# A change to a kernel

A Trainium2 kernel in raw Bass. Each change is traced through the code before it is run; then its result is given, and at the end why.

## The inputs

From the reference program:

~~~python
kernel_name = 'mk_cond_seq_d1_seqx_r4_3995c1'
~~~

The reference program's inputs, by name, type and shape:

~~~text
x: float32 [8, 512, 256]
cond_2048: float32 [8, 512]
mask_BxS_ff1: float32 [8, 512]
L0_cond_norm_w: float32 [256]
L0_cond_norm_b: float32 [256]
L0_cond_q_w: float32 [256, 256]
L0_cond_q_b: float32 [256]
L0_cond_k_w: float32 [256, 256]
L0_cond_k_b: float32 [256]
L0_cond_v_w: float32 [256, 256]
L0_cond_v_b: float32 [256]
L0_cond_emb_w: float32 [512, 512]
L0_cond_emb_b: float32 [512]
L0_cond_sb_norm_w: float32 [256]
L0_cond_sb_norm_b: float32 [256]
L0_cond_out_w: float32 [256, 256]
L0_cond_out_b: float32 [256]
~~~

## The kernel

This version passes the check below. Parts that the changes do not touch are left out, as marked.

~~~python
from contextlib import ExitStack
import concourse.bass as bass
from concourse import mybir
F32 = mybir.dt.float32
BF16 = mybir.dt.bfloat16
ALU = mybir.AluOpType
ACT = mybir.ActivationFunctionType
AXIS_X = mybir.AxisListType.X
P = 128
B, T, D = 8, 512, 256
HEADS = 16
HD = D // HEADS
TE = 512
EPS = 1e-5
MASKED = 1000000.0
CH = T // P
KD = D // P
KE = TE // P
GH = 4
NG = HEADS // GH
GC = GH * HD
STEPS = NG * CH
UNITS = STEPS * GH
MAX_LEAD = 7
P_SLOTS = 4
ST_BANKS = 2
MX_BANKS = 3
JOB_BANKS = 2
PARTS = 3
ROWS_PROD = 6 * HD
ROWS_MASK = ROWS_PROD + PARTS
ROWS_ALL = ROWS_MASK + 2
VW = 32
TWO_ONES = 1.0 + 0x3F80 / 2 ** 23
MID, END = range(2)
JOBS = [
# ... lines 37 to 42 left out
def jobs_at(step, place):
    return [n for n, j in enumerate(JOBS) if j[:2] == (step, place)]
def bank_of(unit, banks):
    return unit % banks if unit < UNITS - 1 else 1
def bank_before(unit, banks):
    return next(v for v in range(unit - 1, unit - UNITS, -1) if bank_of(v % UNITS, banks) == bank_of(unit, banks))
def exists(batch):
    return not isinstance(batch, int) or 0 <= batch < B
def job_exists(kind, i, db, b):
    if kind == "cturn" and i == NG:
        return exists(b + 1)
    return exists(b + db)
def wait(engine, semaphore, count):
    if not isinstance(count, int) or count > 0:
        engine.wait_ge(semaphore, count)
def wait_apart(engine, met, semaphore, count):
    if not isinstance(count, int):
        engine.wait_ge(met, 1)
    wait(engine, semaphore, count)
def attention_layer(nc, x, cond, mask, norm_w, norm_b, q_w, q_b, k_w, k_b, v_w, v_b,
                    emb_w, emb_b, sb_w, sb_b, out_w, out_b, out):
    with ExitStack() as ctx:
        def sb(name, shape, dt=F32):
            return ctx.enter_context(nc.sbuf_tensor(name, shape, dt))
        def psum(name, shape, dt=F32):
            return ctx.enter_context(nc.psum_tensor(name, shape, dt))
        def sem(name):
            return ctx.enter_context(nc.semaphore(name))
        w_qk = sb("w_qk", [P, KD, NG, 2 * GC])
        w_v = sb("w_v", [P, KD, D])
        w_o = sb("w_o", [P, KD, D])
        w_e = sb("w_e", [P, KE, 2 * D])
        nw_col = sb("nw_col", [P, KD])
        nb_col = sb("nb_col", [P, KD])
        nb_wide = sb("nb_wide", [P, KD, P])
        sbw_col = sb("sbw_col", [P, KD])
        sbb_col = sb("sbb_col", [P, KD])
        eb_col = sb("eb_col", [P, 2 * KD])
        qkb_col = sb("qkb_col", [P, NG])
        vb_row = sb("vb_row", [P, D])
        ob_row = sb("ob_row", [P, D])
        ident = sb("ident", [P, P])
        exponent = sb("exponent", [P, CH])
        cond_in = sb("cond_in", [B, TE])
        cond_tanh = sb("cond_tanh", [B, TE])
        cond_silu = sb("cond_silu", [B, TE])
        cond_t = sb("cond_t", [P, KE, B])
        emb_t = sb("emb_t", [P, 2 * KD, B])
        mod_a = sb("mod_a", [P, 2, KD, B])
        mod_b = sb("mod_b", [P, 2, KD, B])
        mod_now = sb("mod_now", [P, 4, KD])
        mask_in = sb("mask_in", [B, T])
        mask_bias = sb("mask_bias", [B, T])
        mask_rest = sb("mask_rest", [B, 2, T])
        mask_parts = sb("mask_parts", [B, PARTS, T], BF16)
        mask_col = sb("mask_col", [P, CH, B])
# ... lines 99 to 107 left out
        x_norm_t = sb("x_norm_t", [P, KD, T])
# ... lines 109 to 111 left out
        q_rows = sb("q_rows", [P, NG, GH, T], BF16)
        k_rows = sb("k_rows", [P, NG, GH, T], BF16)
# ... lines 114 to 128 left out
        h_tanh = sb("h_tanh", [P, KD, T])
        h_lin = sb("h_lin", [P, KD, T])
# ... lines 131 to 133 left out
        st_ps = [psum(f"st_ps{i}", [P, T]) for i in range(ST_BANKS)]
        mx_ps = [psum(f"mx_ps{i}", [P, T]) for i in range(MX_BANKS)]
        pv_ps = psum("pv_ps", [P, T])
        job_ps = [psum(f"job_ps{i}", [P, T]) for i in range(JOB_BANKS)]
        qk_dram = nc.dram_tensor("qk_dram", (NG, PARTS, HD, 2 * GH, T), BF16, kind="Internal").ap()
        mask_dram = nc.dram_tensor("mask_dram", (B, PARTS, T), BF16, kind="Internal").ap()
        x_loaded = sem("x_loaded")
        res_loaded = sem("res_loaded")
        cond_loaded = sem("cond_loaded")
        mask_loaded = sem("mask_loaded")
        weights_loaded = sem("weights_loaded")
        mask_saved = sem("mask_saved")
        parts_saved = [sem(f"parts_saved{i}") for i in range(PARTS)]
        rows_filled = [sem(f"rows_filled{i}") for i in range(NG)]
        max_filled = [sem(f"max_filled{i}") for i in range(NG)]
        out_saved = sem("out_saved")
        consts_ready = sem("consts_ready")
        q_preset = sem("q_preset")
        k_preset = sem("k_preset")
        wide_ready = sem("wide_ready")
        tanh_ready = sem("tanh_ready")
        bias_summed = sem("bias_summed")
        mask_turned = sem("mask_turned")
        silu_ready = sem("silu_ready")
        cond_turned = sem("cond_turned")
        cond_ready = sem("cond_ready")
        emb_ready = sem("emb_ready")
        emb_loaded = sem("emb_loaded")
        scaled = sem("scaled")
        maskp_ready = sem("maskp_ready")
        setup_chain = sem("setup_chain")
        pool_chain = sem("pool_chain")
        split_chain = sem("split_chain")
        setup_done = sem("setup_done")
# ... lines 168 to 178 left out
        xt_ready = sem("xt_ready")
# ... lines 180 to 186 left out
        x_stat_ready = sem("x_stat_ready")
        x_rstd_ready = sem("x_rstd_ready")
        x_norm_ready = sem("x_norm_ready")
# ... lines 190 to 193 left out
        mod_ready = sem("mod_ready")
# ... lines 195 to 200 left out
        def batch_of(view, batch):
            return view[bass.ds(batch, 1)].rearrange("a p c f -> (a p) c f")
        def emptied(kind, i, batch):
            if kind == "proj":
                return part0_ready, NG * batch + i + 1
            if kind == "yturn":
                return y_ready, NG * batch + i + 1
            if kind == "cturn":
                return max_split, NG * batch + i + 1
            of = {"xturn": xt_ready, "vproj": v_plain_ready, "hturn": h_lin_ready, "outp": out_ready}[kind]
            return of, 2 * batch + i + 1
# ... lines 212 to 220 left out
        def run(engine, body, stop=B - 1):
            for b in (-1, 0, 1):
                body(b)
            with engine.Fori(2, stop) as b:
                body(b)
            for b in range(stop, B + 1):
                body(b)
        block = ctx.enter_context(nc.Block())
        @block.tensor
        def _(pe):
            pe.wait_ge(weights_loaded, WEIGHT_DMAS * 16)
            pe.wait_ge(wide_ready, 1)
            for g in range(NG):
                for k in range(KD):
                    pe.matmul(st_ps[0][:, g:g + 1], w_qk[:, k, g, :], nb_col[:, k:k + 1],
                              start=(k == 0), stop=(k == KD - 1))
            for k in range(KD):
                mm = pe.matmul(st_ps[1][:, 0:D], nb_wide[:, k, :], w_v[:, k, :], start=(k == 0), stop=(k == KD - 1))
            mm.then_inc(bias_summed, 1)
            pe.wait_ge(scaled, 1)
            def embedding():
                pe.wait_ge(mask_loaded, 16)
                for c in range(CH):
                    mm = pe.transpose(mx_ps[1][:, c * B:(c + 1) * B], mask_in[:, c * P:(c + 1) * P], ident[0:B, 0:B])
                mm.then_inc(mask_turned, 1)
                pe.wait_ge(silu_ready, 1)
                for k in range(KE):
                    mm = pe.transpose(st_ps[1][:, k * B:(k + 1) * B], cond_silu[:, k * P:(k + 1) * P],
                                      ident[0:B, 0:B])
                mm.then_inc(cond_turned, 1)
                pe.wait_ge(cond_ready, 1)
                pe.wait_ge(emb_loaded, EMB_DMAS * 16)
                for m in range(2 * KD):
                    for k in range(KE):
                        mm = pe.matmul(mx_ps[0][:, m * B:(m + 1) * B], w_e[:, k, m * P:(m + 1) * P], cond_t[:, k, :],
                                       start=(k == 0), stop=(k == KE - 1))
                mm.then_inc(emb_ready, 1)
                pe.wait_ge(setup_done, 1)
            def max_unit(b, t, h):
                ahead = t + MAX_LEAD
                mb, step = (b, ahead) if ahead < STEPS else (b + 1, ahead - STEPS)
                if not exists(mb):
                    return
                g, c = step // CH, step % CH
                if c == 0 and h == 0:
                    pe.wait_ge(rows_filled[g], ROW_DMAS * 16 * (mb + 1))
                u = GH * step + h
                wait(pe, max_done, UNITS * mb + bank_before(u, MX_BANKS) + 1)
                pe.matmul(mx_ps[bank_of(u, MX_BANKS)][:, :], q_rows[0:ROWS_MASK, g, h, c * P:(c + 1) * P],
                          k_rows[0:ROWS_MASK, g, h, :], start=True, stop=True).then_inc(max_ready, 1)
            def st_unit(b, t, h):
                if not exists(b):
                    return
                g, c = t // CH, t % CH
                if c == 0 and h == 0:
                    pe.wait_ge(max_filled[g], 2 * 16 * (b + 1))
                u = GH * t + h
                wait(pe, exp_done, UNITS * b + bank_before(u, ST_BANKS) + 1)
                pe.matmul(st_ps[bank_of(u, ST_BANKS)][:, :], k_rows[0:ROWS_ALL, g, h, c * P:(c + 1) * P],
                          q_rows[0:ROWS_ALL, g, h, :], start=True, stop=True).then_inc(st_ready, 1)
            def pv_step(b, t):
                b, t = (b, t - 1) if t else (b - 1, STEPS - 1)
# ... lines 283 to 289 left out
                for h in range(GH):
                    mm = pe.matmul(pv_ps[VW * h:VW * (h + 1), :], v_rows[:, c, g * GH + h, :], probs[:, t % P_SLOTS, h, :],
                                   start=(c == 0), stop=(c == CH - 1), tile_position=(0, VW * h), skip_group_check=True)
                mm.then_inc(pv_done, 1)
            def job(at, b):
                _, _, kind, i, db = JOBS[at]
                if not job_exists(kind, i, db, b):
                    return
                ps, d = job_ps[at % JOB_BANKS], b + db
                freed = bank_freed(at, b)
                if freed:
                    wait(pe, *freed)
                if kind == "proj":
                    pe.wait_ge(xt_ready, KD * (d + 1))
                    for k in range(KD):
                        mm = pe.matmul(ps[:, :], w_qk[:, k, i, :], x_norm_t[:, k, :], start=(k == 0), stop=(k == KD - 1))
                elif kind == "vproj":
                    pe.wait_ge(xt_ready, KD * (d + 1))
                    for c in range(2):
                        tok = (2 * i + c) * P
                        for k in range(KD):
                            mm = pe.matmul(ps[:, c * D:(c + 1) * D], x_norm_t[:, k, tok:tok + P], w_v[:, k, :],
                                           start=(k == 0), stop=(k == KD - 1))
                elif kind == "xturn":
                    pe.wait_ge(x_norm_ready, CH * (d + 1))
                    for c in range(CH):
                        mm = pe.transpose(ps[:, c * P:(c + 1) * P], x_norm[:, c, i * P:(i + 1) * P], ident[:, :])
                elif kind == "cturn":
                    pe.wait_ge(max_done, GH * CH * (NG * d + i + 1))
                    mm = pe.transpose(ps[0:GH * CH, 0:P], negmax[:, i % 2, :], ident[:, :])
                elif kind == "yturn":
                    pe.wait_ge(yt_ready, NG * d + i + 1)
                    for c in range(CH):
                        mm = pe.transpose(ps[:, c * P:(c + 1) * P], y_t[:, c * P:(c + 1) * P], ident[:, :])
                elif kind == "hturn":
                    pe.wait_ge(y_norm_ready, CH * (d + 1))
                    for c in range(CH):
                        mm = pe.transpose(ps[:, c * P:(c + 1) * P], y_norm[:, c, i * P:(i + 1) * P], ident[:, :])
                else:
                    pe.wait_ge(h_ready, KD * (d + 1))
                    for c in range(2):
                        tok = (2 * i + c) * P
                        for k in range(KD):
                            mm = pe.matmul(ps[:, c * D:(c + 1) * D], h_t[:, k, tok:tok + P], w_o[:, k, :],
                                           start=(k == 0), stop=(k == KD - 1))
                mm.then_inc(turned[kind], 1)
            def body(b):
                for t in range(STEPS):
# ... lines 338 to 343 left out
                        st_unit(b, t, h)
                    for n in jobs_at(t, END):
                        job(n, b)
                    if t == 6 and isinstance(b, int) and b == -1:
                        embedding()
            run(pe, body)
        @block.scalar
        def _(act):
            act.wait_ge(cond_loaded, 16)
            act.activation(cond_tanh[:, :], cond_in[:, :], ACT.Tanh, scale=0.5).then_inc(tanh_ready, 1)
            act.wait_ge(scaled, 1)
            def exp_unit(b, t, h):
                if not exists(b):
                    return
                u = GH * t + h
                if h == 0:
                    wait(act, pv_done, STEPS * b + t - P_SLOTS + 1)
                act.wait_ge(st_ready, UNITS * b + u + 1)
                act.activation(probs[:, t % P_SLOTS, h, :], st_ps[bank_of(u, ST_BANKS)][:, :], ACT.Exp).then_inc(exp_done, 1)
            def read_job(at, b, half):
                _, _, kind, i, db = JOBS[at]
# ... lines 365 to 367 left out
                if kind == "proj" and half == 1:
                    wait(act, parts_saved[0], 16 * (NG * d + i))
                    act.activation(qk_parts[:, 0, :], ps[:, :], ACT.Identity,
                                   bias=qkb_col[:, i:i + 1]).then_inc(part0_ready, 1)
                elif kind == "hturn" and half == 1:
                    act.activation(h_lin[:, i, :], ps[:, :], ACT.Identity, bias=mod_now[:, 2, i:i + 1],
                                   scale=mod_now[:, 0, i:i + 1]).then_inc(h_lin_ready, 1)
                elif half == 1:
                    return
                elif kind == "proj":
                    act.wait_ge(turned["proj"], NG * d + i + 1)
                    wait(act, rest_ready, NG * d + i)
                    act.activation(qk_full[:, :], ps[:, :], ACT.Identity, bias=qkb_col[:, i:i + 1])
                elif kind == "xturn":
                    act.wait_ge(turned["xturn"], KD * d + i + 1)
                    wait(act, turned["proj"], NG * d)
                    act.copy(x_norm_t[:, i, :], ps[:, :]).then_inc(xt_ready, 1)
                elif kind == "vproj":
                    act.wait_ge(turned["vproj"], 2 * d + i + 1)
                    wait(act, v_biased_ready, NG * d)
                    act.copy(v_plain[:, 2 * i:2 * i + 2, :], ps[:, :].rearrange("p (c f) -> p c f", f=D)
                             ).then_inc(v_plain_ready, 1)
                elif kind == "hturn":
                    act.wait_ge(turned["hturn"], KD * d + i + 1)
                    act.wait_ge(mod_ready, d + 1)
                    wait(act, h_ready, KD * d)
                    act.activation(h_tanh[:, i, :], ps[:, :], ACT.Tanh, bias=mod_now[:, 3, i:i + 1],
                                   scale=mod_now[:, 1, i:i + 1])
                elif kind == "cturn":
                    g = i % NG
                    act.wait_ge(max_split, NG * d + i + 1)
                    for part in range(2):
                        act.dma_start(
# ... lines 401 to 403 left out
            def yt_copy(b, t):
                n = t // CH - 1
                b, g = (b, n) if n >= 0 else (b - 1, NG - 1)
                if not exists(b):
                    return
                act.wait_ge(pv_done, STEPS * b + CH * (g + 1))
                wait(act, turned["yturn"], NG * b + g)
                act.copy(y_t[:, :], pv_ps[:, :]).then_inc(yt_ready, 1)
            def body(b):
                for t in range(STEPS):
# ... lines 414 to 428 left out
            run(act, body)
        @block.vector
        def _(dve):
            dve.memset(k_rows[ROWS_PROD:P, :, :, :].bitcast(F32), TWO_ONES).then_inc(k_preset, 1)
            def scale_weights():
                dve.wait_ge(weights_loaded, WEIGHT_DMAS * 16)
                dve.wait_ge(bias_summed, 1)
                dve.tensor_tensor(qkb_col[:, :], qkb_col[:, :], st_ps[0][:, 0:NG], ALU.add)
                dve.tensor_tensor(vb_row[:, :], vb_row[:, :], st_ps[1][:, 0:D], ALU.add)
                for k in range(KD):
                    dve.tensor_scalar(w_qk[:, k, :, :], w_qk[:, k, :, :], nw_col[:, k:k + 1], None, ALU.mult)
                    dve.tensor_scalar(w_v[:, k, :], w_v[:, k, :], nw_col[:, k:k + 1], None, ALU.mult)
                dve.tensor_scalar(w_o[:, :, :], w_o[:, :, :], 0.5, None, ALU.mult).then_inc(scaled, 1)
            def mask_rows():
                dve.wait_ge(mask_loaded, 16)
                dve.tensor_scalar(mask_bias[:, :], mask_in[:, :], -1.0, MASKED, ALU.add, ALU.mult).then_inc(setup_chain, 1)
                dve.wait_ge(setup_chain, 1)
                dve.tensor_copy(mask_parts[:, 0, :], mask_bias[:, :]).then_inc(setup_chain, 1)
                dve.wait_ge(setup_chain, 2)
                dve.tensor_tensor(mask_rest[:, 0, :], mask_bias[:, :], mask_parts[:, 0, :], ALU.subtract).then_inc(setup_chain, 1)
                dve.wait_ge(setup_chain, 3)
                dve.tensor_copy(mask_parts[:, 1, :], mask_rest[:, 0, :]).then_inc(setup_chain, 1)
                dve.wait_ge(setup_chain, 4)
                dve.tensor_tensor(mask_rest[:, 1, :], mask_rest[:, 0, :], mask_parts[:, 1, :], ALU.subtract).then_inc(setup_chain, 1)
                dve.wait_ge(setup_chain, 5)
                dve.tensor_copy(mask_parts[:, 2, :], mask_rest[:, 1, :]).then_inc(maskp_ready, 1)
                dve.wait_ge(tanh_ready, 1)
                dve.scalar_tensor_tensor(cond_tanh[:, :], cond_tanh[:, :], 1.0, cond_in[:, :], ALU.add, ALU.mult
                                         ).then_inc(setup_chain, 1)
                dve.wait_ge(setup_chain, 6)
                dve.tensor_scalar(cond_silu[:, :], cond_tanh[:, :], 0.5, None, ALU.mult).then_inc(silu_ready, 1)
            def embedding():
                dve.wait_ge(mask_turned, 1)
                dve.tensor_copy(mask_col[:, :, :], mx_ps[1][:, 0:CH * B].rearrange("p (c b) -> p c b", b=B))
                dve.wait_ge(cond_turned, 1)
                dve.tensor_copy(cond_t[:, :, :], st_ps[1][:, 0:KE * B].rearrange("p (k b) -> p k b", b=B)).then_inc(cond_ready, 1)
                dve.wait_ge(emb_ready, 1)
                for m in range(2 * KD):
                    dve.tensor_scalar(emb_t[:, m, :], mx_ps[0][:, m * B:(m + 1) * B], eb_col[:, m:m + 1],
                                      1.0 if m < KD else 0.0, ALU.add, ALU.add).then_inc(setup_chain, 1)
                dve.wait_ge(setup_chain, 6 + 2 * KD)
                for k in range(KD):
                    dve.tensor_scalar(mod_a[:, 0, k, :], emb_t[:, k, :], sbw_col[:, k:k + 1], None, ALU.mult)
                    dve.scalar_tensor_tensor(mod_b[:, 0, k, :], emb_t[:, k, :], sbb_col[:, k:k + 1], emb_t[:, KD + k, :],
                                             ALU.mult, ALU.add).then_inc(setup_chain, 1)
                dve.wait_ge(setup_chain, 6 + 3 * KD)
                dve.tensor_scalar(mod_a[:, 1, :, :], mod_a[:, 0, :, :], 0.5, None, ALU.mult)
                dve.tensor_scalar(mod_b[:, 1, :, :], mod_b[:, 0, :, :], 0.5, None, ALU.mult).then_inc(setup_done, 1)
            def max_unit(b, t, h):
                ahead = t + MAX_LEAD
                mb, step = (b, ahead) if ahead < STEPS else (b + 1, ahead - STEPS)
                if not exists(mb):
                    return
                g, c = step // CH, step % CH
                if c == 0 and h == 0:
                    wait(dve, turned["cturn"], NG * mb + g - 1)
                dve.wait_ge(max_ready, UNITS * mb + GH * step + h + 1)
                dve.tensor_reduce(negmax[:, g % 2, h * CH + c:h * CH + c + 1], mx_ps[bank_of(GH * step + h, MX_BANKS)][:, :],
                                  AXIS_X, ALU.max, negate=True).then_inc(max_done, 1)
            def stats(src, raw, c):
                dve.bn_stats(raw[:, c, :], src[:, c, :]).then_inc(bn_ready, 1)
            def moments(raw, mv, negmean, vareps, ready, nth):
                dve.wait_ge(bn_ready, 2 * CH * nth + CH)
                dve.memset(spacer[:, :], 0.0)
                for c in range(CH):
                    dve.bn_aggr(mv[:, c, :], raw[:, c, :]).then_inc(bn_ready, 1)
                dve.wait_ge(bn_ready, 2 * CH * (nth + 1))
                dve.tensor_scalar(negmean[:, :], mv[:, :, 0], -1.0, None, ALU.mult)
                dve.tensor_scalar(vareps[:, :], mv[:, :, 1], EPS, None, ALU.add).then_inc(ready, 1)
# ... lines 498 to 557 left out
            def y_stat(b, t, h):
                if not exists(b - 1):
                    return
                if t == 3:
                    if h == 0:
                        dve.wait_ge(y_ready, NG * b)
                        wait(dve, y_norm_ready, CH * (b - 1))
                    stats(y, y_stats, h)
                elif h == 0:
                    moments(y_stats, y_mv, y_negmean, y_vareps, y_stat_ready, nth_stats(b, 1))
            def body(b):
                for t in range(STEPS):
# ... lines 570 to 587 left out
                        if t in (3, 4):
                            y_stat(b, t, h)
                    if t == 1 and isinstance(b, int) and b == -1:
                        scale_weights()
                        mask_rows()
                    if t == 6 and isinstance(b, int) and b == -1:
                        embedding()
            def nth_stats(b, which):
                if not isinstance(b, int):
                    return 2 * b + which
                return sum(exists(i + 1) + exists(i - 1) for i in range(-1, b)) + (which if exists(b + 1) else 0)
            run(dve, body)
        @block.gpsimd
        def _(pool):
            pool.memset(ident[:, :], 1.0).then_inc(pool_chain, 1)
            pool.memset(exponent[:, :], -0.5)
            pool.wait_ge(pool_chain, 1)
            pool.affine_select(ident[:, :], ident[:, :], pattern=[[-1, P]], compare_op=ALU.is_equal, fill=0.0,
                               base=0, channel_multiplier=1).then_inc(consts_ready, 1)
            pool.wait_ge(consts_ready, 1)
            pool.memset(q_rows[ROWS_PROD:P, :, :, :].bitcast(F32), TWO_ONES).then_inc(q_preset, 1)
            pool.wait_ge(q_preset, 1)
            pool.wait_ge(weights_loaded, WEIGHT_DMAS * 16)
            pool.tensor_copy(nb_wide[:, :, :], nb_col[:, :].unsqueeze(2).broadcast_to((P, KD, P))).then_inc(wide_ready, 1)
            def preset_values():
                pool.memset(v_rows[:, :, :, :], 0.0).then_inc(pool_chain, 1)
                pool.wait_ge(pool_chain, 2)
                pool.memset(v_rows[:, :, :, HD:HD + 1], 1.0).then_inc(pool_chain, 1)
                pool.wait_ge(pool_chain, 3)
            def norm(src, dst, negmean, vareps, rstd, stat_ready, rstd_ready, norm_ready, d):
                pool.wait_ge(stat_ready, d + 1)
                pool.tensor_tensor(rstd[:, :], vareps[:, :], exponent[:, :], ALU.pow).then_inc(rstd_ready, 1)
                wait_apart(pool, wide_ready, rstd_ready, d + 1)
                for c in range(CH):
                    pool.tensor_scalar(dst[:, c, :], src[:, c, :], negmean[:, c:c + 1], rstd[:, c:c + 1],
                                       ALU.add, ALU.mult).then_inc(norm_ready, 1)
            def take_rest(b, i, db):
                if not exists(b + db):
                    return
                n = NG * (b + db) + i
                pool.wait_ge(part0_ready, n + 1)
                wait(pool, part1_ready, n)
                wait(pool, part2_ready, n)
                pool.tensor_tensor(qk_rest[:, :], qk_full[:, :], qk_parts[:, 0, :], ALU.subtract).then_inc(rest_ready, 1)
            def take_part2(b, i, db):
                if not exists(b + db):
                    return
                n = NG * (b + db) + i
                pool.wait_ge(part1_ready, n + 1)
                wait(pool, parts_saved[2], 16 * n)
                pool.tensor_tensor(qk_parts[:, 2, :], qk_rest[:, :], qk_parts[:, 1, :], ALU.subtract).then_inc(part2_ready, 1)
            def values(b, g):
                if not exists(b):
                    return
                n = NG * b + g
                pool.wait_ge(v_plain_ready, 2 * (b + 1))
                wait(pool, v_ready, n)
                pool.tensor_tensor(v_biased[:, :, :], v_plain[:, :, g * GC:(g + 1) * GC],
                                   vb_row[:, g * GC:(g + 1) * GC].unsqueeze(1).broadcast_to((P, CH, GC)),
                                   ALU.add).then_inc(v_biased_ready, 1)
                pool.wait_ge(v_biased_ready, n + 1)
                wait(pool, pv_done, STEPS * (b - 1) + CH * (g + 1))
                pool.tensor_tensor(v_rows[:, :, g * GH:(g + 1) * GH, 0:HD],
                                   v_biased[:, :, :].rearrange("p c (h l) -> p c h l", l=HD),
                                   mask_now[:, :].unsqueeze(2).unsqueeze(3).broadcast_to((P, CH, GH, HD)),
                                   ALU.mult).then_inc(v_ready, 1)
            def body(b):
                take_rest(b, 3, 0)
                if exists(b + 1):
                    wait(pool, turned["xturn"], KD * (b + 1))
                    norm(x_in, x_norm, x_negmean, x_vareps, x_rstd, x_stat_ready, x_rstd_ready, x_norm_ready, b + 1)
                take_part2(b, 3, 0)
                if isinstance(b, int) and b == -1:
                    preset_values()
                values(b, 3)
                if exists(b - 1):
                    wait(pool, turned["hturn"], KD * (b - 1))
                    norm(y, y_norm, y_negmean, y_vareps, y_rstd, y_stat_ready, y_rstd_ready, y_norm_ready, b - 1)
                    wait(pool, h_lin_ready, KD * (b - 1))
                    for n, src in enumerate((mod_a, mod_b)):
                        mm = pool.tensor_copy(mod_now[:, 2 * n:2 * n + 2, :],
                                              src[:, :, :, bass.ds(b - 1, 1)].rearrange("p a k b -> p a (k b)"))
                    mm.then_inc(mod_ready, 1)
                for g in range(NG - 1):
                    take_rest(b, g, 1)
                    take_part2(b, g, 1)
                    if g == 0 and exists(b + 1):
                        wait(pool, v_ready, NG * (b + 1))
                        if isinstance(b, int) and b == -1:
                            pool.wait_ge(setup_done, 1)
                        pool.tensor_copy(mask_now[:, :], mask_col[:, :, bass.ds(b + 1, 1)].rearrange("p c b -> p (c b)")
                                         ).then_inc(now_ready, 1)
                        pool.wait_ge(now_ready, b + 2)
                    values(b + 1, g)
                    if g == 0 and exists(b - 1):
                        pool.wait_ge(res_loaded, 16 * b)
                        pool.tensor_tensor(x_res[:, :, :], x_res[:, :, :],
                                           ob_row[:, :].unsqueeze(1).broadcast_to((P, CH, D)), ALU.add).then_inc(res_ready, 1)
            run(pool, body)
        @block.sync
        def _(sp):
            for c in range(X_DMAS):
                sp.dma_start(x_in[:, 2 * c:2 * c + 2, :], batch_of(x_dram, 0)[:, 2 * c:2 * c + 2, :]).then_inc(x_loaded, 16)
            with nc.allow_non_contiguous_dma(reason="small vectors, once"):
                loads = [(nb_col[:, :], norm_b.rearrange("(k p) -> p k", p=P)),
                         (nw_col[:, :], norm_w.rearrange("(k p) -> p k", p=P))]
                for k in range(KD):
                    for n, w in enumerate((q_w, k_w)):
                        loads.append((w_qk[:, k, :, n * GC:(n + 1) * GC],
                                      w[k * P:(k + 1) * P, :].rearrange("p (g c) -> p g c", c=GC)))
                for n, src in enumerate((q_b, k_b)):
                    loads.append((qkb_col[n * GC:(n + 1) * GC, :], src.rearrange("(g c) -> c g", c=GC)))
                loads.append((w_v[:, :, :], v_w.rearrange("(k p) n -> p k n", p=P)))
                loads.append((vb_row[:, :], v_b.rearrange("(a n) -> a n", a=1).broadcast_to((P, D))))
                loads.append((w_o[:, :, :], out_w.rearrange("(k p) n -> p k n", p=P)))
                assert len(loads) == WEIGHT_DMAS
                for dst, src in loads:
                    sp.dma_start(dst, src).then_inc(weights_loaded, 16)
                sp.dma_start(mask_in[:, :], mask[:, :]).then_inc(mask_loaded, 16)
                sp.dma_start(cond_in[:, :], cond[:, :]).then_inc(cond_loaded, 16)
                loads = [(sbw_col[:, :], sb_w.rearrange("(k p) -> p k", p=P)),
                         (sbb_col[:, :], sb_b.rearrange("(k p) -> p k", p=P)),
                         (eb_col[:, :], emb_b.rearrange("(k p) -> p k", p=P)),
                         (ob_row[:, :], out_b.rearrange("(a n) -> a n", a=1).broadcast_to((P, D))),
                         (w_e[:, :, :], emb_w.rearrange("(k p) n -> p k n", p=P))]
                assert len(loads) == EMB_DMAS
                for dst, src in loads:
                    sp.dma_start(dst, src).then_inc(emb_loaded, 16)
            sp.wait_ge(maskp_ready, 1)
            sp.dma_start(mask_dram[:, :, :], mask_parts[:, :, :]).then_inc(mask_saved, 16)
            sp.wait_ge(mask_saved, 16)
            sp.wait_ge(q_preset, 1)
            sp.wait_ge(k_preset, 1)
            def spread(b, i, db):
                d = b + db
# ... lines 723 to 725 left out
                for part, ready in enumerate((part0_ready, part1_ready, part2_ready)):
                    sp.wait_ge(ready, n + 1)
                    sp.dma_start(qk_dram[i, part].rearrange("l h t -> h l t"), qk_parts[:, part, :]
                                 ).then_inc(parts_saved[part], 16)
# ... lines 730 to 741 left out
            def store(b, i):
                if not exists(b):
                    return
                wait_apart(sp, maskp_ready, out_ready, 2 * b + i + 1)
                sp.dma_start(batch_of(out_dram, b)[:, 2 * i:2 * i + 2, :], out_sb[:, 2 * i:2 * i + 2, :]
                             ).then_inc(out_saved, 16)
            def body(b):
# ... lines 749 to 752 left out
                if exists(b + 2):
                    wait_apart(sp, maskp_ready, x_norm_ready, CH * (b + 2))
                    for c in range(X_DMAS):
                        sp.dma_start(x_in[:, 2 * c:2 * c + 2, :], batch_of(x_dram, b + 2)[:, 2 * c:2 * c + 2, :]
# ... lines 757 to 759 left out
                for i in range(2):
                    if exists(b - 1):
                        wait_apart(sp, maskp_ready, out_ready, 2 * (b - 1) + i + 1)
                        sp.dma_start(batch_of(out_dram, b - 1)[:, 2 * i:2 * i + 2, :], out_sb[:, 2 * i:2 * i + 2, :]
                                     ).then_inc(out_saved, 16)
                    if i == 0:
                        spread(b, 2, 1)
            run(sp, body, B - 2)
            sp.wait_ge(out_saved, 2 * 16 * B)
X_DMAS = 2
WEIGHT_DMAS = 2 + 2 * KD + 2 + 3
EMB_DMAS = 5
ROW_DMAS = 7
_INS = ["x", "cond_2048", "mask_BxS_ff1", "L0_cond_norm_w", "L0_cond_norm_b", "L0_cond_q_w", "L0_cond_q_b",
        "L0_cond_k_w", "L0_cond_k_b", "L0_cond_v_w", "L0_cond_v_b", "L0_cond_emb_w", "L0_cond_emb_b",
        "L0_cond_sb_norm_w", "L0_cond_sb_norm_b", "L0_cond_out_w", "L0_cond_out_b"]
def kernel(**inputs):
# ... lines 777 to 782 left out
    for name in _INS:
        a = _np.ascontiguousarray(inputs[name])
        arrays[f"in_{name}"] = a
        args.append(nc.dram_tensor(f"in_{name}", a.shape, _mybir.dt.from_np(a.dtype), kind="ExternalInput").ap())
    args.append(nc.dram_tensor("out_0", (B, T, D), F32, kind="ExternalOutput").ap())
# ... lines 788 to 791 left out
~~~

## The check

Each version is built for the chip and then run in the instruction-level simulator with its race detector on. The run must end, and the outputs must be finite and agree with the reference within bounds. A version can fail by a data race, a semaphore race, a deadlock, NaN or inf, wrong values, a read of memory that it has not written, or a refusal by the build. The simulator fills memory that was never written with NaN and refuses most reads of bytes that still belong to an earlier tile.

## Change 1, to the kernel above

~~~diff
--- before.py
+++ after.py
@@ -74,7 +74,6 @@
         w_e = sb("w_e", [P, KE, 2 * D])
         nw_col = sb("nw_col", [P, KD])
         nb_col = sb("nb_col", [P, KD])
-        nb_wide = sb("nb_wide", [P, KD, P])
         sbw_col = sb("sbw_col", [P, KD])
         sbb_col = sb("sbb_col", [P, KD])
         eb_col = sb("eb_col", [P, 2 * KD])
@@ -88,9 +87,9 @@
         cond_silu = sb("cond_silu", [B, TE])
         cond_t = sb("cond_t", [P, KE, B])
         emb_t = sb("emb_t", [P, 2 * KD, B])
-        mod_a = sb("mod_a", [P, 2, KD, B])
-        mod_b = sb("mod_b", [P, 2, KD, B])
-        mod_now = sb("mod_now", [P, 4, KD])
+        mod_full = sb("mod_full", [P, 2, KD, B])
+        mod_half = sb("mod_half", [P, 2, KD, B])
+        mod_now = sb("mod_now", [P, 2, KD])
         mask_in = sb("mask_in", [B, T])
         mask_bias = sb("mask_bias", [B, T])
         mask_rest = sb("mask_rest", [B, 2, T])
@@ -141,6 +140,7 @@
         res_loaded = sem("res_loaded")
         cond_loaded = sem("cond_loaded")
         mask_loaded = sem("mask_loaded")
+        norm_loaded = sem("norm_loaded")
         weights_loaded = sem("weights_loaded")
         mask_saved = sem("mask_saved")
         parts_saved = [sem(f"parts_saved{i}") for i in range(PARTS)]
@@ -150,16 +150,14 @@
         consts_ready = sem("consts_ready")
         q_preset = sem("q_preset")
         k_preset = sem("k_preset")
-        wide_ready = sem("wide_ready")
         tanh_ready = sem("tanh_ready")
-        bias_summed = sem("bias_summed")
         mask_turned = sem("mask_turned")
+        mask_col_ready = sem("mask_col_ready")
         silu_ready = sem("silu_ready")
         cond_turned = sem("cond_turned")
         cond_ready = sem("cond_ready")
         emb_ready = sem("emb_ready")
         emb_loaded = sem("emb_loaded")
-        scaled = sem("scaled")
         maskp_ready = sem("maskp_ready")
         setup_chain = sem("setup_chain")
         pool_chain = sem("pool_chain")
@@ -228,34 +226,23 @@
         block = ctx.enter_context(nc.Block())
         @block.tensor
         def _(pe):
-            pe.wait_ge(weights_loaded, WEIGHT_DMAS * 16)
-            pe.wait_ge(wide_ready, 1)
-            for g in range(NG):
-                for k in range(KD):
-                    pe.matmul(st_ps[0][:, g:g + 1], w_qk[:, k, g, :], nb_col[:, k:k + 1],
-                              start=(k == 0), stop=(k == KD - 1))
-            for k in range(KD):
-                mm = pe.matmul(st_ps[1][:, 0:D], nb_wide[:, k, :], w_v[:, k, :], start=(k == 0), stop=(k == KD - 1))
-            mm.then_inc(bias_summed, 1)
-            pe.wait_ge(scaled, 1)
+            pe.wait_ge(consts_ready, 1)
+            pe.wait_ge(mask_loaded, 16)
+            for c in range(CH):
+                mm = pe.transpose(st_ps[0][:, c * B:(c + 1) * B], mask_in[:, c * P:(c + 1) * P], ident[0:B, 0:B])
+            mm.then_inc(mask_turned, 1)
+            pe.wait_ge(silu_ready, 1)
+            for k in range(KE):
+                mm = pe.transpose(st_ps[1][:, k * B:(k + 1) * B], cond_silu[:, k * P:(k + 1) * P], ident[0:B, 0:B])
+            mm.then_inc(cond_turned, 1)
             def embedding():
-                pe.wait_ge(mask_loaded, 16)
-                for c in range(CH):
-                    mm = pe.transpose(mx_ps[1][:, c * B:(c + 1) * B], mask_in[:, c * P:(c + 1) * P], ident[0:B, 0:B])
-                mm.then_inc(mask_turned, 1)
-                pe.wait_ge(silu_ready, 1)
-                for k in range(KE):
-                    mm = pe.transpose(st_ps[1][:, k * B:(k + 1) * B], cond_silu[:, k * P:(k + 1) * P],
-                                      ident[0:B, 0:B])
-                mm.then_inc(cond_turned, 1)
                 pe.wait_ge(cond_ready, 1)
                 pe.wait_ge(emb_loaded, EMB_DMAS * 16)
                 for m in range(2 * KD):
                     for k in range(KE):
-                        mm = pe.matmul(mx_ps[0][:, m * B:(m + 1) * B], w_e[:, k, m * P:(m + 1) * P], cond_t[:, k, :],
+                        mm = pe.matmul(st_ps[0][:, m * B:(m + 1) * B], w_e[:, k, m * P:(m + 1) * P], cond_t[:, k, :],
                                        start=(k == 0), stop=(k == KE - 1))
                 mm.then_inc(emb_ready, 1)
-                pe.wait_ge(setup_done, 1)
             def max_unit(b, t, h):
                 ahead = t + MAX_LEAD
                 mb, step = (b, ahead) if ahead < STEPS else (b + 1, ahead - STEPS)
@@ -274,6 +261,8 @@
                 g, c = t // CH, t % CH
                 if c == 0 and h == 0:
                     pe.wait_ge(max_filled[g], 2 * 16 * (b + 1))
+                    if isinstance(b, int) and b == 0 and g == 0:
+                        pe.wait_ge(setup_done, 1)
                 u = GH * t + h
                 wait(pe, exp_done, UNITS * b + bank_before(u, ST_BANKS) + 1)
                 pe.matmul(st_ps[bank_of(u, ST_BANKS)][:, :], k_rows[0:ROWS_ALL, g, h, c * P:(c + 1) * P],
@@ -300,6 +289,8 @@
                 if freed:
                     wait(pe, *freed)
                 if kind == "proj":
+                    if isinstance(d, int) and d == 0 and i == 0:
+                        pe.wait_ge(weights_loaded, WEIGHT_DMAS * 16)
                     pe.wait_ge(xt_ready, KD * (d + 1))
                     for k in range(KD):
                         mm = pe.matmul(ps[:, :], w_qk[:, k, i, :], x_norm_t[:, k, :], start=(k == 0), stop=(k == KD - 1))
@@ -344,14 +335,14 @@
                         st_unit(b, t, h)
                     for n in jobs_at(t, END):
                         job(n, b)
-                    if t == 6 and isinstance(b, int) and b == -1:
+                    if t == 8 and isinstance(b, int) and b == -1:
                         embedding()
             run(pe, body)
         @block.scalar
         def _(act):
             act.wait_ge(cond_loaded, 16)
             act.activation(cond_tanh[:, :], cond_in[:, :], ACT.Tanh, scale=0.5).then_inc(tanh_ready, 1)
-            act.wait_ge(scaled, 1)
+            act.wait_ge(norm_loaded, 2 * 16)
             def exp_unit(b, t, h):
                 if not exists(b):
                     return
@@ -370,7 +361,7 @@
                     act.activation(qk_parts[:, 0, :], ps[:, :], ACT.Identity,
                                    bias=qkb_col[:, i:i + 1]).then_inc(part0_ready, 1)
                 elif kind == "hturn" and half == 1:
-                    act.activation(h_lin[:, i, :], ps[:, :], ACT.Identity, bias=mod_now[:, 2, i:i + 1],
+                    act.activation(h_lin[:, i, :], ps[:, :], ACT.Identity, bias=mod_now[:, 1, i:i + 1],
                                    scale=mod_now[:, 0, i:i + 1]).then_inc(h_lin_ready, 1)
                 elif half == 1:
                     return
@@ -381,7 +372,8 @@
                 elif kind == "xturn":
                     act.wait_ge(turned["xturn"], KD * d + i + 1)
                     wait(act, turned["proj"], NG * d)
-                    act.copy(x_norm_t[:, i, :], ps[:, :]).then_inc(xt_ready, 1)
+                    act.activation(x_norm_t[:, i, :], ps[:, :], ACT.Identity, bias=nb_col[:, i:i + 1],
+                                   scale=nw_col[:, i:i + 1]).then_inc(xt_ready, 1)
                 elif kind == "vproj":
                     act.wait_ge(turned["vproj"], 2 * d + i + 1)
                     wait(act, v_biased_ready, NG * d)
@@ -391,8 +383,8 @@
                     act.wait_ge(turned["hturn"], KD * d + i + 1)
                     act.wait_ge(mod_ready, d + 1)
                     wait(act, h_ready, KD * d)
-                    act.activation(h_tanh[:, i, :], ps[:, :], ACT.Tanh, bias=mod_now[:, 3, i:i + 1],
-                                   scale=mod_now[:, 1, i:i + 1])
+                    act.activation(h_tanh[:, i, :], ps[:, :], ACT.Tanh, bias=mod_now[:, 1, i:i + 1],
+                                   scale=mod_now[:, 0, i:i + 1])
                 elif kind == "cturn":
                     g = i % NG
                     act.wait_ge(max_split, NG * d + i + 1)
@@ -429,51 +421,43 @@
             run(act, body)
         @block.vector
         def _(dve):
-            dve.memset(k_rows[ROWS_PROD:P, :, :, :].bitcast(F32), TWO_ONES).then_inc(k_preset, 1)
-            def scale_weights():
-                dve.wait_ge(weights_loaded, WEIGHT_DMAS * 16)
-                dve.wait_ge(bias_summed, 1)
-                dve.tensor_tensor(qkb_col[:, :], qkb_col[:, :], st_ps[0][:, 0:NG], ALU.add)
-                dve.tensor_tensor(vb_row[:, :], vb_row[:, :], st_ps[1][:, 0:D], ALU.add)
-                for k in range(KD):
-                    dve.tensor_scalar(w_qk[:, k, :, :], w_qk[:, k, :, :], nw_col[:, k:k + 1], None, ALU.mult)
-                    dve.tensor_scalar(w_v[:, k, :], w_v[:, k, :], nw_col[:, k:k + 1], None, ALU.mult)
-                dve.tensor_scalar(w_o[:, :, :], w_o[:, :, :], 0.5, None, ALU.mult).then_inc(scaled, 1)
             def mask_rows():
                 dve.wait_ge(mask_loaded, 16)
                 dve.tensor_scalar(mask_bias[:, :], mask_in[:, :], -1.0, MASKED, ALU.add, ALU.mult).then_inc(setup_chain, 1)
-                dve.wait_ge(setup_chain, 1)
+                dve.wait_ge(setup_chain, 2)
                 dve.tensor_copy(mask_parts[:, 0, :], mask_bias[:, :]).then_inc(setup_chain, 1)
-                dve.wait_ge(setup_chain, 2)
+                dve.wait_ge(setup_chain, 3)
                 dve.tensor_tensor(mask_rest[:, 0, :], mask_bias[:, :], mask_parts[:, 0, :], ALU.subtract).then_inc(setup_chain, 1)
-                dve.wait_ge(setup_chain, 3)
+                dve.wait_ge(setup_chain, 4)
                 dve.tensor_copy(mask_parts[:, 1, :], mask_rest[:, 0, :]).then_inc(setup_chain, 1)
-                dve.wait_ge(setup_chain, 4)
+                dve.wait_ge(setup_chain, 5)
                 dve.tensor_tensor(mask_rest[:, 1, :], mask_rest[:, 0, :], mask_parts[:, 1, :], ALU.subtract).then_inc(setup_chain, 1)
-                dve.wait_ge(setup_chain, 5)
+                dve.wait_ge(setup_chain, 6)
                 dve.tensor_copy(mask_parts[:, 2, :], mask_rest[:, 1, :]).then_inc(maskp_ready, 1)
+                dve.memset(k_rows[ROWS_PROD:P, :, :, :].bitcast(F32), TWO_ONES).then_inc(k_preset, 1)
+            def silu_of_cond():
                 dve.wait_ge(tanh_ready, 1)
                 dve.scalar_tensor_tensor(cond_tanh[:, :], cond_tanh[:, :], 1.0, cond_in[:, :], ALU.add, ALU.mult
                                          ).then_inc(setup_chain, 1)
-                dve.wait_ge(setup_chain, 6)
+                dve.wait_ge(setup_chain, 1)
                 dve.tensor_scalar(cond_silu[:, :], cond_tanh[:, :], 0.5, None, ALU.mult).then_inc(silu_ready, 1)
-            def embedding():
                 dve.wait_ge(mask_turned, 1)
-                dve.tensor_copy(mask_col[:, :, :], mx_ps[1][:, 0:CH * B].rearrange("p (c b) -> p c b", b=B))
+                dve.tensor_copy(mask_col[:, :, :], st_ps[0][:, 0:CH * B].rearrange("p (c b) -> p c b", b=B)
+                                ).then_inc(mask_col_ready, 1)
                 dve.wait_ge(cond_turned, 1)
                 dve.tensor_copy(cond_t[:, :, :], st_ps[1][:, 0:KE * B].rearrange("p (k b) -> p k b", b=B)).then_inc(cond_ready, 1)
+            def embedding():
                 dve.wait_ge(emb_ready, 1)
                 for m in range(2 * KD):
-                    dve.tensor_scalar(emb_t[:, m, :], mx_ps[0][:, m * B:(m + 1) * B], eb_col[:, m:m + 1],
+                    dve.tensor_scalar(emb_t[:, m, :], st_ps[0][:, m * B:(m + 1) * B], eb_col[:, m:m + 1],
                                       1.0 if m < KD else 0.0, ALU.add, ALU.add).then_inc(setup_chain, 1)
                 dve.wait_ge(setup_chain, 6 + 2 * KD)
                 for k in range(KD):
-                    dve.tensor_scalar(mod_a[:, 0, k, :], emb_t[:, k, :], sbw_col[:, k:k + 1], None, ALU.mult)
-                    dve.scalar_tensor_tensor(mod_b[:, 0, k, :], emb_t[:, k, :], sbb_col[:, k:k + 1], emb_t[:, KD + k, :],
+                    dve.tensor_scalar(mod_full[:, 0, k, :], emb_t[:, k, :], sbw_col[:, k:k + 1], None, ALU.mult)
+                    dve.scalar_tensor_tensor(mod_full[:, 1, k, :], emb_t[:, k, :], sbb_col[:, k:k + 1], emb_t[:, KD + k, :],
                                              ALU.mult, ALU.add).then_inc(setup_chain, 1)
                 dve.wait_ge(setup_chain, 6 + 3 * KD)
-                dve.tensor_scalar(mod_a[:, 1, :, :], mod_a[:, 0, :, :], 0.5, None, ALU.mult)
-                dve.tensor_scalar(mod_b[:, 1, :, :], mod_b[:, 0, :, :], 0.5, None, ALU.mult).then_inc(setup_done, 1)
+                dve.tensor_scalar(mod_half[:, :, :, :], mod_full[:, :, :, :], 0.5, None, ALU.mult).then_inc(setup_done, 1)
             def max_unit(b, t, h):
                 ahead = t + MAX_LEAD
                 mb, step = (b, ahead) if ahead < STEPS else (b + 1, ahead - STEPS)
@@ -588,9 +572,9 @@
                         if t in (3, 4):
                             y_stat(b, t, h)
                     if t == 1 and isinstance(b, int) and b == -1:
-                        scale_weights()
+                        silu_of_cond()
                         mask_rows()
-                    if t == 6 and isinstance(b, int) and b == -1:
+                    if t == 8 and isinstance(b, int) and b == -1:
                         embedding()
             def nth_stats(b, which):
                 if not isinstance(b, int):
@@ -604,12 +588,8 @@
             pool.wait_ge(pool_chain, 1)
             pool.affine_select(ident[:, :], ident[:, :], pattern=[[-1, P]], compare_op=ALU.is_equal, fill=0.0,
                                base=0, channel_multiplier=1).then_inc(consts_ready, 1)
-            pool.wait_ge(consts_ready, 1)
-            pool.memset(q_rows[ROWS_PROD:P, :, :, :].bitcast(F32), TWO_ONES).then_inc(q_preset, 1)
-            pool.wait_ge(q_preset, 1)
-            pool.wait_ge(weights_loaded, WEIGHT_DMAS * 16)
-            pool.tensor_copy(nb_wide[:, :, :], nb_col[:, :].unsqueeze(2).broadcast_to((P, KD, P))).then_inc(wide_ready, 1)
-            def preset_values():
+            def presets():
+                pool.memset(q_rows[ROWS_PROD:P, :, :, :].bitcast(F32), TWO_ONES).then_inc(q_preset, 1)
                 pool.memset(v_rows[:, :, :, :], 0.0).then_inc(pool_chain, 1)
                 pool.wait_ge(pool_chain, 2)
                 pool.memset(v_rows[:, :, :, HD:HD + 1], 1.0).then_inc(pool_chain, 1)
@@ -617,7 +597,7 @@
             def norm(src, dst, negmean, vareps, rstd, stat_ready, rstd_ready, norm_ready, d):
                 pool.wait_ge(stat_ready, d + 1)
                 pool.tensor_tensor(rstd[:, :], vareps[:, :], exponent[:, :], ALU.pow).then_inc(rstd_ready, 1)
-                wait_apart(pool, wide_ready, rstd_ready, d + 1)
+                wait_apart(pool, consts_ready, rstd_ready, d + 1)
                 for c in range(CH):
                     pool.tensor_scalar(dst[:, c, :], src[:, c, :], negmean[:, c:c + 1], rstd[:, c:c + 1],
                                        ALU.add, ALU.mult).then_inc(norm_ready, 1)
@@ -658,23 +638,23 @@
                     norm(x_in, x_norm, x_negmean, x_vareps, x_rstd, x_stat_ready, x_rstd_ready, x_norm_ready, b + 1)
                 take_part2(b, 3, 0)
                 if isinstance(b, int) and b == -1:
-                    preset_values()
+                    presets()
                 values(b, 3)
                 if exists(b - 1):
                     wait(pool, turned["hturn"], KD * (b - 1))
                     norm(y, y_norm, y_negmean, y_vareps, y_rstd, y_stat_ready, y_rstd_ready, y_norm_ready, b - 1)
                     wait(pool, h_lin_ready, KD * (b - 1))
-                    for n, src in enumerate((mod_a, mod_b)):
-                        mm = pool.tensor_copy(mod_now[:, 2 * n:2 * n + 2, :],
-                                              src[:, :, :, bass.ds(b - 1, 1)].rearrange("p a k b -> p a (k b)"))
-                    mm.then_inc(mod_ready, 1)
+                    if isinstance(b, int) and b == 1:
+                        pool.wait_ge(setup_done, 1)
+                    pool.tensor_copy(mod_now[:, :, :], mod_half[:, :, :, bass.ds(b - 1, 1)].rearrange("p a k b -> p a (k b)")
+                                     ).then_inc(mod_ready, 1)
                 for g in range(NG - 1):
                     take_rest(b, g, 1)
                     take_part2(b, g, 1)
                     if g == 0 and exists(b + 1):
                         wait(pool, v_ready, NG * (b + 1))
                         if isinstance(b, int) and b == -1:
-                            pool.wait_ge(setup_done, 1)
+                            pool.wait_ge(mask_col_ready, 1)
                         pool.tensor_copy(mask_now[:, :], mask_col[:, :, bass.ds(b + 1, 1)].rearrange("p c b -> p (c b)")
                                          ).then_inc(now_ready, 1)
                         pool.wait_ge(now_ready, b + 2)
@@ -689,27 +669,25 @@
             for c in range(X_DMAS):
                 sp.dma_start(x_in[:, 2 * c:2 * c + 2, :], batch_of(x_dram, 0)[:, 2 * c:2 * c + 2, :]).then_inc(x_loaded, 16)
             with nc.allow_non_contiguous_dma(reason="small vectors, once"):
-                loads = [(nb_col[:, :], norm_b.rearrange("(k p) -> p k", p=P)),
-                         (nw_col[:, :], norm_w.rearrange("(k p) -> p k", p=P))]
-                for k in range(KD):
-                    for n, w in enumerate((q_w, k_w)):
-                        loads.append((w_qk[:, k, :, n * GC:(n + 1) * GC],
-                                      w[k * P:(k + 1) * P, :].rearrange("p (g c) -> p g c", c=GC)))
+                for dst, src in ((nb_col, norm_b), (nw_col, norm_w)):
+                    sp.dma_start(dst[:, :], src.rearrange("(k p) -> p k", p=P)).then_inc(norm_loaded, 16)
+                sp.dma_start(cond_in[:, :], cond[:, :]).then_inc(cond_loaded, 16)
+                sp.dma_start(mask_in[:, :], mask[:, :]).then_inc(mask_loaded, 16)
+                loads = [(w_qk[:, k, :, n * GC:(n + 1) * GC], w[k * P:(k + 1) * P, :].rearrange("p (g c) -> p g c", c=GC))
+                         for k in range(KD) for n, w in enumerate((q_w, k_w))]
                 for n, src in enumerate((q_b, k_b)):
                     loads.append((qkb_col[n * GC:(n + 1) * GC, :], src.rearrange("(g c) -> c g", c=GC)))
                 loads.append((w_v[:, :, :], v_w.rearrange("(k p) n -> p k n", p=P)))
                 loads.append((vb_row[:, :], v_b.rearrange("(a n) -> a n", a=1).broadcast_to((P, D))))
-                loads.append((w_o[:, :, :], out_w.rearrange("(k p) n -> p k n", p=P)))
                 assert len(loads) == WEIGHT_DMAS
                 for dst, src in loads:
                     sp.dma_start(dst, src).then_inc(weights_loaded, 16)
-                sp.dma_start(mask_in[:, :], mask[:, :]).then_inc(mask_loaded, 16)
-                sp.dma_start(cond_in[:, :], cond[:, :]).then_inc(cond_loaded, 16)
                 loads = [(sbw_col[:, :], sb_w.rearrange("(k p) -> p k", p=P)),
                          (sbb_col[:, :], sb_b.rearrange("(k p) -> p k", p=P)),
                          (eb_col[:, :], emb_b.rearrange("(k p) -> p k", p=P)),
                          (ob_row[:, :], out_b.rearrange("(a n) -> a n", a=1).broadcast_to((P, D))),
-                         (w_e[:, :, :], emb_w.rearrange("(k p) n -> p k n", p=P))]
+                         (w_e[:, :, :], emb_w.rearrange("(k p) n -> p k n", p=P)),
+                         (w_o[:, :, :], out_w.rearrange("(k p) n -> p k n", p=P))]
                 assert len(loads) == EMB_DMAS
                 for dst, src in loads:
                     sp.dma_start(dst, src).then_inc(emb_loaded, 16)
@@ -767,8 +745,8 @@
             run(sp, body, B - 2)
             sp.wait_ge(out_saved, 2 * 16 * B)
 X_DMAS = 2
-WEIGHT_DMAS = 2 + 2 * KD + 2 + 3
-EMB_DMAS = 5
+WEIGHT_DMAS = 2 * KD + 2 + 2
+EMB_DMAS = 6
 ROW_DMAS = 7
 _INS = ["x", "cond_2048", "mask_BxS_ff1", "L0_cond_norm_w", "L0_cond_norm_b", "L0_cond_q_w", "L0_cond_q_b",
         "L0_cond_k_w", "L0_cond_k_b", "L0_cond_v_w", "L0_cond_v_b", "L0_cond_emb_w", "L0_cond_emb_b",
~~~

### Trace

1. The hunks in order.
- Buffers: `nb_wide` goes, `mod_a`/`mod_b` become `mod_full`/`mod_half`, and `mod_now` shrinks to [P, 2, KD].
- Semaphores: `norm_loaded` and `mask_col_ready` are new; `wide_ready`, `bias_summed` and `scaled` go.
- PE: the bias matmuls go. Mask and cond transposes move to the front, into `st_ps[0]` and `st_ps[1]`. Embedding matmuls go to `st_ps[0]` at t == 8. `setup_done` is awaited in the first `st_unit`, and `weights_loaded` in the first proj.
- ACT: waits for `norm_loaded` 32; xturn applies `nw_col` and `nb_col`; hturn uses `mod_now` rows 0 and 1 for both halves.
- DVE: `scale_weights` goes, `silu_of_cond` runs before `mask_rows`, `setup_chain` is renumbered, the `k_rows` memset moves, and embedding moves to t == 8.
- Pool: the waits on `consts_ready`, `q_preset` and `weights_loaded` go, `presets` replaces `preset_values`, and `wait_apart` uses `consts_ready`. The `mod_now` copy becomes one, and two other waits change.
- SP: load lists are regrouped, with new WEIGHT_DMAS and EMB_DMAS.

2. Is the arithmetic kept? Before, q came from x_norm @ (nw*w) plus a bias with nb@w. Now x_norm_t = nw*x_norm + nb is multiplied by the raw weights, which is the same value. The v path shares x_norm_t. For h, the old product was 0.5*w_o times lin times (1 + tanh(lin/2)). Now both operands take lin/2 from `mod_half`, and w_o is raw. The 0.5 appears once either way. The combining lines are left out, but their form need not change.

3. DMA counts. WEIGHT_DMAS = 2*2+2+2 = 8; the list holds 4 weight slices, 2 biases, w_v and vb_row, so 8. EMB_DMAS = 6; the list holds sbw, sbb, eb, ob, w_e and w_o, so 6. `norm_loaded` gets two increments of 16, and ACT waits for 32. All of these are full totals, so partial completion cannot satisfy them.

4. `setup_chain` by hand. `silu_of_cond` gives 1 and waits 1. `mask_rows` gives 2, waits 2; gives 3, waits 3; gives 4, waits 4; gives 5, waits 5; gives 6, waits 6. Embedding adds 4 and waits 6+4 = 10, then adds 2 and waits 6+6 = 12. Each wait is the exact current total, so the RAW on `mod_full` is closed by the wait for 12: the unsignalled `tensor_scalar` precedes the signalled operation for each k.

5. Does `st_ps[0]` collide? PE writes the mask transposes and signals `mask_turned`; DVE copies after waiting for it. PE meanwhile writes `st_ps[1]`, another bank. Embedding then waits `cond_ready`, set by the copy after the mask copy in the strict-FIFO DVE queue. DVE reads the embedding result after `emb_ready`. The next PE write of that bank is `st_unit` with b = 0, t = 0, h = 0, which waits `setup_done`. Bank 0 is safe; bank 1 was read before `cond_ready`.

6. Is there a cycle at startup? PE waits `silu_ready` before its body. DVE needs `tanh_ready`, which ACT gives after `cond_loaded` alone. For b = -1, `max_unit` has no batch until t = 9, since 9+7 = 16 gives mb = 0, after embedding at t = 8. SP's `spread` needs `maskp_ready`, `q_preset` and `k_preset`: DVE reaches its two after silu and mask work, and Pool reaches `presets` after the first norm. No printed edge points back. JOBS is left out, so the END work at t = 8 cannot be enumerated.

7. Who writes the weights before they are read? proj with d = 0, i = 0 waits for all 128. ACT reads `qkb_col` after `turned["proj"]`. `vproj` reads `w_v` without its own wait, so it leans on proj coming earlier in JOBS, which is not printed. Pool reads `vb_row` after `v_plain_ready`. `w_o` and `w_e` come under `emb_loaded`, awaited by PE's embedding. `ob_row` is read by Pool at b = 1 after its `setup_done` wait, and that rests on embedding. `nw_col` and `nb_col` are under `norm_loaded` on ACT.

8. Pool, with its removed waits. It was: memset `ident` (`pool_chain` 1), memset `exponent` with no increment, wait `pool_chain` 1, `affine_select` giving `consts_ready`, then `pool.wait_ge(consts_ready, 1)`. That last wait came after `exponent` in the queue and vouched for it. `pool_chain` 1 does not: its increment belongs to the earlier `ident` memset.

9. What stands between the `exponent` memset and its first reader now? In the body with b = -1, `take_rest(-1, 3, 0)` returns. `wait(pool, turned["xturn"], 0)` has an int count of 0 and emits nothing. `norm` runs `pool.wait_ge(stat_ready, 1)` and then `ALU.pow` over `vareps` and `exponent`. The new `wait_apart(pool, consts_ready, ...)` stands after the pow, and for an int count it emits only the `rstd_ready` wait. So no Pool completion is awaited directly before the pow.

10. Could `x_stat_ready` carry the order indirectly? It would if DVE had passed `mask_turned`, since PE waits `consts_ready` before the mask transposes. DVE waits `mask_turned` only in `silu_of_cond`, at the end of t == 1. `x_stat` and the step it runs in are left out. The printed `moments` itself waits only `bn_ready`. Setup work placed after t == 1's units suggests that the x statistics precede it, in which case `x_stat_ready` depends on the x load and DVE operations alone.

11. Does Pool's queue order suffice by itself? The bytes are on the same partitions, and both operands start at partition 0, hence the same Q7 core, so the cross-core hazard of the Trainium skill's GPSIMD Engine Reference is not what applies. Yet the kernel awaits its own completion for same-partition Pool chains: `rstd` after pow, `mask_now` after `now_ready`, and `v_rows` between memsets. Queue position is not treated as completion there. The `exponent` pair lacks such a wait; a Pool read of bytes that an earlier Pool instruction wrote, without a completion edge, is what a race detector reports.

12. Remaining places. `mask_now` waits `mask_col_ready`, set by the copy itself. `mod_now` at b = 1 waits `setup_done`, and later trips follow it. ACT's reads of `mod_now` precede `h_lin_ready`. `mod_half` is one [P, 4*B] range, legal on DVE. The `q_rows` memset has no later Pool access and SP waits `q_preset`. `v_rows` still waits `pool_chain` 3. Space shrinks.

13. Weighing. Arithmetic, counts, bank reuse and loads close, with `vproj` order unseen. The open fault is `exponent`: its memset and first read on Pool lost the `consts_ready` wait, and only an unprinted placement of the x statistics could restore the order. The forecast is a data race on `exponent` at the first norm, with residual doubt over that placement.

Verdict before the run: it fails with a data race (chance of passing: 35 in 100).

### Result

The version failed with a data race.

~~~text
RaceCondition: Single-core race (core 0)
READ(exponent) without proper synchronization with prior op WRITE(exponent) which is Pool instruction #6, but this READ is only synchronized with Pool instructions through #5.
Prior Instruction I-4362 :  PL Memset out=[dt.float32@exponent_set:[[4, 128], [1, 4]]] mode=Const constant=3204448256 
Current Instruction I-4366 :  PL TensorTensor wait:S[x_stat_ready]>=1 out=[dt.float32@x_rstd_set:[[4, 128], [1, 4]]] in=[dt.float32@x_vareps_set:[[4, 128], [1, 4]], dt.float32@exponent_set:[[4, 128], [1, 4]]] op=AluOpType.pow  update:S[x_rstd_ready]++1
~~~

## Trying a fix

Steps 8 to 11 found it: write #6 is the Pool memset of `exponent`, I-4366 is the `ALU.pow` read, and #5 is the `ident` memset that `pool_chain` 1 covers. Writing `exponent` first puts it under that awaited count and keeps the `consts_ready` wait dropped.

~~~diff
--- before.py
+++ after.py
@@ -584,6 +584,6 @@
         @block.gpsimd
         def _(pool):
+            pool.memset(exponent[:, :], -0.5)
             pool.memset(ident[:, :], 1.0).then_inc(pool_chain, 1)
-            pool.memset(exponent[:, :], -0.5)
             pool.wait_ge(pool_chain, 1)
             pool.affine_select(ident[:, :], ident[:, :], pattern=[[-1, P]], compare_op=ALU.is_equal, fill=0.0,
~~~

`pool_chain` reaches 1 when the second memset completes, and Pool completes in order, so the existing wait covers `exponent` before the first pow and every later one. No count or space total changes, and `ident` stays covered for `affine_select`. The remaining doubt is a second fault hidden by this early stop, chiefly the place of `vproj` relative to the first proj, which rests on the unprinted JOBS. Chance of passing: 86 in 100.

The patched version failed with a data race.

~~~text
RaceCondition: Serialization hazard (Pool instruction with Q7 core 6 writing SBUF partitions 96-111 then Pool instruction with Q7 core 0 writing SBUF partitions 96-111): the earlier instruction is Pool instruction #13 and engine Pool is only synchronized with Pool instructions through #9 when the current instruction issues; two Q7 cores both reading, or both writing, the same 16 SBUF partitions at the same time can corrupt data and hang the Pool engine (seen on trn2 hardware). Make the Pool engine wait for the earlier instruction's completion before it issues the current one.
Earlier instruction:
[cut]
~~~

### A second try, on top of the first

The `exponent` race is gone; a fault it hid now shows. The message is cut before it names the instructions. `ROWS_PROD` is 6 * 16 = 96, so the `q_rows` memset in `presets` starts at partition 96 and core 0 takes 96-111, which is core 6's share of a 128-partition operand. At b = -1 it follows the four `tensor_scalar` writes of `x_norm`. The `rstd_ready` wait covers the pow, likely #9; the four writes are then #10 to #13, all unawaited. The change moved the memset here from behind the dropped `consts_ready` wait. It also dropped the `q_preset` wait, so the full-width `v_rows` memset meets the reverse overlap. Both sides need a completion wait: `x_norm_ready` at `CH` before and `q_preset` at 1 after, which keeps the memset in its late place.

~~~diff
--- before.py
+++ after.py
@@ -590,5 +590,7 @@
                                base=0, channel_multiplier=1).then_inc(consts_ready, 1)
             def presets():
+                pool.wait_ge(x_norm_ready, CH)
                 pool.memset(q_rows[ROWS_PROD:P, :, :, :].bitcast(F32), TWO_ONES).then_inc(q_preset, 1)
+                pool.wait_ge(q_preset, 1)
                 pool.memset(v_rows[:, :, :, :], 0.0).then_inc(pool_chain, 1)
                 pool.wait_ge(pool_chain, 2)
~~~

The first norm adds exactly `CH` to `x_norm_ready`, and its four increments precede the new wait, so the wait is met and covers #13. The `q_preset` wait separates the `q_rows` memset from the full-width `v_rows` memset. Both waits rest on earlier Pool work, so neither can close a cycle. No other printed Pool operand starts off partition 0. A further hidden fault in the weight loads or the left-out job order remains possible. Chance of passing: 87 in 100.

The patched version passed the check.

The pass confirms that nothing else printed or hidden trips the check, the `vproj` order included; the patched version was not run on a chip. The patch cures both faults and keeps the late presets. It gives up only the overlap of the norm's tail with the `q_rows` memset, and of that memset with the first `v_rows` memset. The `q_preset` wait was not tested alone. The numbering from #9 to #13 rests partly on instruction counting the run did not print.

## Why change 1 failed

Two rules decide the case. From the first message: a read needs an awaited completion that covers the write, or an explicit drain between the two, and an awaited increment on a later compute instruction of the same queue can serve. Before the change the `consts_ready` wait did so for `exponent`.

From the second message: in a Pool instruction the Q7 cores are counted from the operand's start partition, so two instructions that both write, or both read, the same 16 partitions through different cores need a completion wait or an explicit drain between them, in either order. Here one write starts at partition 96 and the other starts at 0 and covers all 128. Before the change the `consts_ready` and `q_preset` waits stood on the two sides of the `q_rows` memset.

On a chip (not run) harm from the `exponent` pair is unlikely. Both operands start at the same partition and cover the same rows, so each Q7 core reads bytes it wrote itself, with `affine_select` between. The GPSIMD Engine Reference of the Trainium skill describes the stale read for partitions that a different core wrote. The second fault is different: two cores on the same 16 partitions are a real hazard on trn2, so there the checker guards the hardware.

The trace in hindsight. Steps 8 and 9 decided the first failure, and they hold.

Step 10 rested on left-out lines, where `x_stat` is called. The first message settles its doubt: the `x_stat_ready` wait did not bring a late enough Pool completion along. Step 11 inferred the checker's rule from the kernel's habits, and the message confirms it.

The second fault was missed. Step 11 set the cross-core hazard aside for `exponent`, rightly, but did not carry the question to operands that start elsewhere. Step 12 looked at the `q_rows` memset only for later accesses to its own bytes, while the hazard goes by partitions and by core, whatever the tensor. Step 13 therefore named `exponent` as the one open fault, which was one too few. The lost `q_preset` wait of step 1 and `ROWS_PROD` = 96 were both in print.

The `vproj` order doubt of step 7 is settled by the passing run, which leaves those loads and waits unchanged.

To carry over. When a startup wait on an engine's own semaphore is removed because its named producer seems covered, list every earlier instruction on that queue whose completion the wait covered, with or without an increment of its own, such as the `exponent` memset, and find what completion wait still stands before the first access that conflicts with it. On Pool, also compare the start partitions of overlapping partition ranges in instructions with no completion wait between them, even of different tensors: the wait may be what keeps two Q7 cores off the same partitions.
